# A change to a kernel

A Trainium2 kernel in Tile for eight cores. Each change is traced through the code before it is run; then its result is given, and at the end why.

## The inputs

From the reference program:

~~~python
kernel_name = 'mk_seq_postln_d2_jaxref_r8_e1a34d'
~~~

The reference program's inputs, by name, type and shape, before any split over the cores:

~~~text
L0_attn_x: bfloat16 [2, 512, 256]
L0_attn_Wq: bfloat16 [256, 256]
L0_attn_Wk: bfloat16 [256, 256]
L0_attn_Wv: bfloat16 [256, 256]
L0_attn_Wo: bfloat16 [256, 256]
L0_ffn_SU_ug: bfloat16 [256]
L0_ffn_SU_dp: bfloat16 [1024]
L0_ffn_Wscale_ug: bfloat16 [2048]
L0_ffn_Wscale_dp: bfloat16 [256]
L0_ffn_W_up: bfloat16 [1024, 256]
L0_ffn_W_gate: bfloat16 [1024, 256]
L0_ffn_W_down: bfloat16 [256, 1024]
L1_attn_w_qkv: bfloat16 [3072, 256]
L1_attn_w_out: bfloat16 [256, 2048]
L1_attn_q_norm_w: bfloat16 [64]
L1_attn_k_norm_w: bfloat16 [64]
L1_ffn_w_gate: bfloat16 [1024, 256]
L1_ffn_w_up: bfloat16 [1024, 256]
L1_ffn_w_down: bfloat16 [256, 1024]
~~~

## The kernel

This version passes the check below.

~~~python
import numpy as np
import ml_dtypes
from concourse import mybir
import concourse.bass as bass
BF = mybir.dt.bfloat16
F32 = mybir.dt.float32
I32 = mybir.dt.int32
A = mybir.AluOpType
AF = mybir.ActivationFunctionType
X = mybir.AxisListType.X
def input_shard_spec():
    return {"L0_attn_x": ("core_a", None, None)}
def _hadamard(n):
    h = np.ones((1, 1))
    while h.shape[0] < n:
        h = np.block([[h, h], [h, -h]])
    return h
def _tables():
    p = np.arange(128)
    cols = {}
    cols["ident"] = np.eye(128)
    cols["par"] = None
    cols["cmask"] = None
    cols["sel"] = np.stack([p < 64, p >= 64], 1) * 1.0
    cols["one"] = np.ones((128, 1))
    cols["pad"] = np.zeros((128, 1))
    cols["END1"] = np.zeros((128, 0))
    h = _hadamard(128)
    cols["h1024"] = np.concatenate([h / 32, -h / 32], 1)
    cols["h256"] = np.concatenate([h / 16, -h / 16], 1)
    m0 = []
    for c in range(4):
        q = np.arange(32)
        tok = 4 * q + c
        m0.append((p[:, None] <= tok[None, :]).astype(np.float64))
    cols["cmask"] = np.concatenate(m0, 1)
    i = (4 * np.arange(16)[None, :] + np.arange(4)[:, None]).reshape(-1)
    kp = np.concatenate([i, i + 64])[:, None]
    std = np.where((i[None, :] < kp) & (kp <= i[None, :] + 64), 0.0, -1e30)
    first = np.where(kp <= i[None, :], 0.0, -1e30)
    std2 = np.concatenate([std, std], 1)
    first2 = np.concatenate([first, first], 1)
    cols["wmask0"] = np.concatenate([first2, std2, std2, std2], 1)
    cols["wmask1"] = np.concatenate([std2] * 4, 1)
    par = ((p // 16) % 2)[:, None]
    cols["par"] = np.concatenate([(1 - par) * 0.25, par * 0.25], 1)
    inv = 1.0 / 10000.0 ** (np.arange(0, 64, 2) / 64.0)
    pos = (64 * np.arange(8)[:, None] + i[None, :]).reshape(-1)
    ang = pos[:, None] * inv[None, :]
    cos = np.concatenate([np.cos(ang), np.cos(ang)], 1).reshape(4, 128, 64).transpose(1, 0, 2)
    sin = np.concatenate([np.sin(ang), -np.sin(ang)], 1).reshape(4, 128, 64).transpose(1, 0, 2)
    cols["cos"] = cos.reshape(128, 256)
    cols["sin"] = sin.reshape(128, 256)
    off, at = {}, 0
    for k, v in cols.items():
        off[k] = (at, v.shape[1])
        at += v.shape[1]
    return np.concatenate(list(cols.values()), 1).astype(ml_dtypes.bfloat16), off
def kernel(tc, ins, outs):
    nc = tc.nc
    with (
        nc.allow_low_precision(reason="bf16 activations"),
        tc.sbuf_pool(name="w", bufs=1) as W,
        tc.sbuf_pool(name="r", bufs=3) as R,
        tc.psum_pool(name="pb", bufs=2) as PB,
        tc.psum_pool(name="pm", bufs=3) as PM,
        tc.psum_pool(name="pw", bufs=1) as PW,
        tc.manual_schedule(engines={mybir.EngineType.PE, mybir.EngineType.SP, mybir.EngineType.Pool}),
    ):
        _body(tc, nc, ins, outs[0], W, R, PB, PM, PW)
def _body(tc, nc, ins, out, W, R, PB, PM, PW):
    V, S, G, PE, SP = nc.vector, nc.scalar, nc.gpsimd, nc.tensor, nc.sync
    groups = [list(range(8))]
    def pm(dt=F32, n=512, name="pm"):
        return PM.tile([128, n], dt, name=name, tag="pm")
    def pb(name="pb"):
        return PB.tile([128, 2, 512], F32, name=name, tag="pb")
    wsrc_t = W.tile([128, 512], BF, name="wsrc_t")
    V.memset(wsrc_t[:], 0.0)
    wps = PW.tile([128, 512], F32, name="wps")
    def warm(n, cols=512):
        for _ in range(n):
            PE.matmul(wps[:, 0:cols], lhsT=wsrc_t[:, 0:128], rhs=wsrc_t[:, 0:cols], start=True, stop=True)
    x = ins["L0_attn_x"]
    xT = W.tile([128, 2, 512], BF, name="xT")
    SP.dma_start_transpose(out=xT[:], in_=x[0, :, :])
    def wload(key, rows, cols):
        t = W.tile([128, cols // 128, rows], BF, name="T_" + key)
        SP.dma_start_transpose(out=t[:], in_=ins[key][:, :])
        return t
    tab, off = _tables()
    dtab = nc.inline_tensor(tab)
    n1 = off["END1"][0]
    ct1 = W.tile([128, n1], BF, name="ct1")
    S.dma_start(out=ct1[:], in_=dtab[:, 0:n1])
    rows = W.tile([26, 128], BF, name="rows")
    S.dma_start(out=rows[0:2, :], in_=ins["L0_ffn_SU_ug"].rearrange("(k p) -> k p", p=128))
    S.dma_start(out=rows[2:10, :], in_=ins["L0_ffn_SU_dp"].rearrange("(k p) -> k p", p=128))
    S.dma_start(out=rows[10:26, :], in_=ins["L0_ffn_Wscale_ug"].rearrange("(k p) -> k p", p=128))
    wk = wload("L0_attn_Wk", 256, 256)
    wq = wload("L0_attn_Wq", 256, 256)
    wv = wload("L0_attn_Wv", 256, 256)
    wd0 = wload("L0_ffn_W_down", 256, 1024)
    ct2 = W.tile([128, tab.shape[1] - n1], BF, name="ct2")
    SP.dma_start(out=ct2[:], in_=dtab[:, n1:])
    wo = wload("L0_attn_Wo", 256, 256)
    wg0 = wload("L0_ffn_W_gate", 1024, 256)
    wu0 = wload("L0_ffn_W_up", 1024, 256)
    pid_sp = SP.partition_id()
    wqkv = W.tile([128, 2, 384], BF, name="wqkv")
    wsrc = ins["L1_attn_w_qkv"]
    SP.dma_start_transpose(out=wqkv[:, :, 0:256], in_=wsrc[bass.ds(pid_sp * 256, 256), :])
    SP.dma_start_transpose(out=wqkv[:, :, 256:320], in_=wsrc[bass.ds(pid_sp * 64 + 2048, 64), :])
    SP.dma_start_transpose(out=wqkv[:, :, 320:384], in_=wsrc[bass.ds(pid_sp * 64 + 2560, 64), :])
    wout = wload("L1_attn_w_out", 256, 2048)
    def C(k):
        a, n = off[k]
        if a < n1:
            return ct1[:, a : a + n]
        return ct2[:, a - n1 : a - n1 + n]
    ident = C("ident")
    def row(key, n, name):
        t = W.tile([128, n], BF, name=name)
        G.dma_start(out=t[:], in_=ins[key][:].partition_broadcast(128))
        return t
    ws_d = row("L0_ffn_Wscale_dp", 256, "ws_d")
    qnw = row("L1_attn_q_norm_w", 64, "qnw")
    knw = row("L1_attn_k_norm_w", 64, "knw")
    tenth = W.tile([128, 1], F32, name="tenth")
    V.memset(tenth[:], 0.1)
    neghalf = W.tile([128, 1], F32, name="neghalf")
    V.memset(neghalf[:], -0.5)
    v1 = W.tile([128, 4, 16, 17], BF, name="v1")
    G.memset(v1[:, :, :, 16:17], 1.0)
    wt = W.tile([128, 4, 16, 128], BF, name="wt")
    for j in range(1, 4):
        G.memset(wt[:, j, :, 0 : 32 * j], 0.0)
    va = [W.tile([128, 7, 65], BF, name="va%d" % b) for b in range(2)]
    for b in range(2):
        G.memset(va[b][:, :, 64:65], 1.0)
    pid_v = V.partition_id()
    cpos = V.snap(pid_v % 4)
    warm(9)
    xq = W.tile([128, 2, 128], BF, name="xq")
    V.tensor_copy(xq[:], xT[:].rearrange("p k (q c) -> p k q c", c=4)[:, :, :, bass.ds(cpos, 1)].rearrange("p k q c -> p k (q c)"))
    cmask = W.tile([128, 32], BF, name="cmask")
    V.tensor_copy(cmask[:], ct1[:, bass.ds(cpos * 32 + off["cmask"][0], 32)])
    par = W.tile([128, 2], F32, name="par")
    V.tensor_copy(par[:], C("par"))
    kT = W.tile([128, 2, 512], BF, name="kT")
    for oc in range(2):
        ps = pm()
        for k in range(2):
            PE.matmul(ps[:], lhsT=wk[:, k, 128 * oc : 128 * oc + 128], rhs=xT[:, k, :], start=k == 0, stop=k == 1)
        (S.copy if oc else V.tensor_copy)(kT[:, oc, :], ps[:])
    qbd = W.tile([128, 2, 2, 128], BF, name="qbd")
    ps = pm()
    for oc in range(2):
        for k in range(2):
            PE.matmul(ps[:, 128 * oc : 128 * oc + 128], lhsT=wq[:, k, 128 * oc : 128 * oc + 128], rhs=xq[:, k, :], start=k == 0, stop=k == 1)
    V.tensor_scalar(qbd[:, :, 0, :], ps[:, 0:256].rearrange("p (a q) -> p a q", a=2), par[:, 0:1], None, A.mult)
    S.mul(qbd[:, :, 1, :], ps[:, 0:256].rearrange("p (a q) -> p a q", a=2), par[:, 1:2])
    def vproj(half):
        ps = pm()
        for t in range(2):
            T = 2 * half + t
            for k in range(2):
                PE.matmul(ps[:, 256 * t : 256 * t + 256], lhsT=xT[:, k, 128 * T : 128 * T + 128], rhs=wv[:, k, :], start=k == 0, stop=k == 1)
        (S.copy if half else V.tensor_copy)(
            v1[:, 2 * half : 2 * half + 2, :, 0:16].rearrange("p t h d -> p (t h) d"), ps[:].rearrange("p (h d) -> p h d", d=16)
        )
    def scores(j):
        n = 128 - 32 * j
        for rp in range(2):
            ps = pb()
            for oc in range(2):
                for rr in range(2):
                    r = 2 * rp + rr
                    PE.matmul(
                        ps[:, rr, 2 * oc * n : 2 * oc * n + 2 * n],
                        lhsT=kT[32 * r : 32 * r + 32, oc, 128 * j : 128 * j + 128],
                        rhs=qbd[32 * r : 32 * r + 32, oc, :, 32 * j : 128],
                        start=True, stop=True,
                    )
            dst = wt[:, j, 8 * rp : 8 * rp + 8, 32 * j : 128].rearrange("p (r a) q -> p r a q", r=2)
            src = ps[:, :, 0 : 4 * n].rearrange("p r (a q) -> p r a q", a=4)
            if rp:
                V.tensor_scalar(dst, src, 0.1, 0.0, A.add, A.max)
            else:
                S.activation(dst, src, AF.Relu, bias=tenth[:, 0:1])
            dg = wt[:, j, 8 * rp : 8 * rp + 8, 32 * j : 32 * j + 32]
            (V if rp or j == 3 else G).tensor_tensor(dg, dg, cmask[:, None, :].to_broadcast((128, 8, 32)), A.mult)
    wdp = W.tile([128, 8, 256], BF, name="wdp")
    h1024 = C("h1024")
    def prep(pair):
        ps = pm()
        for t in range(2):
            o = 2 * pair + t
            for k in range(8):
                neg = 128 if bin(o & k).count("1") % 2 else 0
                PE.matmul(ps[:, 256 * t : 256 * t + 256], lhsT=h1024[:, neg : neg + 128], rhs=wd0[:, k, :], start=k == 0, stop=k == 7)
        for t in range(2):
            o = 2 * pair + t
            S.mul(wdp[:, o, :], ps[:, 256 * t : 256 * t + 256], s_all[:, o : o + 1])
            G.tensor_tensor(wdp[:, o, :], wdp[:, o, :], ws_d[:], A.mult)
    scores(0)
    vproj(0)
    vproj(1)
    scores(1)
    rps = pm(BF, 32, "rps")
    PE.transpose(rps[:, 0:26], rows[:], ident[0:26, 0:26])
    cols = W.tile([128, 26], F32, name="cols")
    S.copy(cols[:], rps[:, 0:26])
    su_ug, su_dp, ws_u, ws_g = cols[:, 0:2], cols[:, 2:10], cols[:, 10:18], cols[:, 18:26]
    half_g = W.tile([128, 8], F32, name="half_g")
    G.tensor_scalar(half_g[:], ws_g, 0.5, None, A.mult)
    s_all = W.tile([128, 8], F32, name="s_all")
    G.tensor_tensor(s_all[:], half_g[:], ws_u, A.mult)
    G.tensor_tensor(s_all[:], s_all[:], su_dp, A.mult)
    prep(0)
    scores(2)
    prep(1)
    scores(3)
    prep(2)
    av = pm()
    first = True
    for j in range(4):
        for h in range(16):
            oc, r, e = h // 8, (h // 2) % 4, h % 2
            PE.matmul(
                av[:, 17 * h : 17 * h + 17], lhsT=wt[:, j, 4 * r + 2 * oc + e, :], rhs=v1[:, j, h, :],
                start=first, stop=j == 3, skip_group_check=True,
            )
            first = False
    avv = av[:, 0:272].rearrange("p (h d) -> p h d", d=17)
    den = W.tile([128, 16], F32, name="den")
    V.tensor_scalar(den[:], avv[:, :, 16], 1e-6, None, A.add)
    V.reciprocal(den[:], den[:])
    at = W.tile([128, 16, 16], BF, name="at")
    V.tensor_tensor(at[:], avv[:, :, 0:16], den[:, :, None].to_broadcast((128, 16, 16)), A.mult)
    def transpose256(src, name):
        tp = pm(BF, 256, "tp")
        for k in range(2):
            PE.transpose(tp[:, 128 * k : 128 * k + 128], src[:, 128 * k : 128 * k + 128], ident)
        return tp
    def layernorm(y, name):
        st = R.tile([128, 6], F32, name="st")
        V.bn_stats(st[:], y)
        ag = R.tile([128, 2], F32, name="ag")
        V.bn_aggr(ag[:], st[:])
        ve = R.tile([128, 1], F32, name="ve")
        G.tensor_scalar(ve[:], ag[:, 1:2], 1e-5, None, A.add)
        rstd = R.tile([128, 1], F32, name="rstd")
        G.tensor_tensor(rstd[:], ve[:], neghalf[:], A.pow)
        xn = W.tile([128, 256], BF, name=name)
        V.tensor_scalar(xn[:], y, ag[:, 0:1], rstd[:, 0:1], A.subtract, A.mult)
        return xn
    prep(3)
    tp = transpose256(at[:].rearrange("p h d -> p (h d)"), "atT")
    atT = W.tile([128, 2, 128], BF, name="atT")
    V.tensor_copy(atT[:].rearrange("p k q -> p (k q)"), tp[:])
    y = pm()
    PE.matmul(y[:, 0:128], lhsT=xq[:, 0, :], rhs=ident, start=True, stop=False, skip_group_check=True)
    PE.matmul(y[:, 128:256], lhsT=xq[:, 1, :], rhs=ident, start=False, stop=False, skip_group_check=True)
    for k in range(2):
        PE.matmul(y[:, 0:256], lhsT=atT[:, k, :], rhs=wo[:, k, :], start=False, stop=k == 1, skip_group_check=True)
    warm(7)
    x1 = layernorm(y[:, 0:256], "x1")
    rc = W.tile([128, 4, 5, 64], BF, name="rc")
    rs = W.tile([128, 4, 5, 64], BF, name="rs")
    def rope_tables():
        for dst, k in ((rc, "cos"), (rs, "sin")):
            src = C(k).rearrange("p (t d) -> p t d", d=64)
            for h in range(5):
                w = qnw if h < 4 else knw
                G.tensor_tensor(dst[:, :, h, :], src, w[:, None, :].to_broadcast((128, 4, 64)), A.mult)
    tp = transpose256(x1[:], "x1T")
    x1s = W.tile([128, 2, 128], BF, name="x1s")
    V.tensor_scalar(x1s[:, 0, :], tp[:, 0:128], su_ug[:, 0:1], None, A.mult)
    S.mul(x1s[:, 1, :], tp[:, 128:256], su_ug[:, 1:2])
    h256 = C("h256")
    ps = pm()
    for o in range(2):
        for k in range(2):
            neg = 128 if (o and k) else 0
            PE.matmul(ps[:, 128 * o : 128 * o + 128], lhsT=h256[:, neg : neg + 128], rhs=x1s[:, k, :], start=k == 0, stop=k == 1)
    zT = W.tile([128, 2, 128], BF, name="zT")
    V.tensor_copy(zT[:, 0, :], ps[:, 0:128])
    S.copy(zT[:, 1, :], ps[:, 128:256])
    rope_tables()
    def ffn(wg, wu, wd, rhs, res, scaled, name):
        h = W.tile([128, 8, 128], BF, name=name)
        y = pm()[:, 0:256]
        PE.matmul(y[:], lhsT=ident, rhs=res[:], start=True, stop=False)
        for half in range(2):
            gu = pb()
            g, u = gu[:, 0, :], gu[:, 1, :]
            for w, ps in ((wg, g), (wu, u)):
                for i in range(4):
                    o = 128 * (4 * half + i)
                    for k in range(2):
                        PE.matmul(ps[:, 128 * i : 128 * i + 128], lhsT=w[:, k, o : o + 128], rhs=rhs[:, k, :], start=k == 0, stop=k == 1)
            t = R.tile([128, 512], F32, name="tanh")
            if scaled:
                for i in range(4):
                    S.activation(t[:, 128 * i : 128 * i + 128], g[:, 128 * i : 128 * i + 128], AF.Tanh, scale=half_g[:, 4 * half + i : 4 * half + i + 1])
            else:
                S.activation(t[:], g, AF.Tanh, scale=0.5)
            a = R.tile([128, 512], F32, name="silu")
            V.scalar_tensor_tensor(a[:], t[:], 1.0, g, A.add, A.mult)
            hh = h[:, 4 * half : 4 * half + 4, :].rearrange("p a q -> p (a q)")
            if scaled:
                V.tensor_tensor(hh, u, a[:], A.mult)
            else:
                V.scalar_tensor_tensor(hh, u, 0.5, a[:], A.mult, A.mult)
        warm(2)
        for k in range(4):
            PE.matmul(y[:], lhsT=h[:, k, :], rhs=wd[:, k, :], start=False, stop=False)
        warm(2)
        for k in range(4, 8):
            PE.matmul(y[:], lhsT=h[:, k, :], rhs=wd[:, k, :], start=False, stop=k == 7)
        warm(7)
        return y[:]
    x2 = layernorm(ffn(wg0, wu0, wdp, zT, x1, True, "h0"), "x2")
    tp = transpose256(x2[:], "x2T")
    x2T = W.tile([128, 2, 128], BF, name="x2T")
    V.tensor_copy(x2T[:].rearrange("p k q -> p (k q)"), tp[:])
    warm(10)
    x2a = W.tile([128, 8, 2, 128], BF, name="x2a")
    with tc.collective(replica_groups=groups, shared_outs=[x2a[:]], sems=1) as cc:
        cc.remote_dma_broadcast_einops(x2a[:], x2T[:], remote_sem=cc.sems[0], repeat="R p k f -> S p R k f")
        cc.wait_inc(cc.sems[0], 16, acquire=[x2a[:]])
    wg1 = wload("L1_ffn_w_gate", 1024, 256)
    wu1 = wload("L1_ffn_w_up", 1024, 256)
    wd1 = wload("L1_ffn_w_down", 256, 1024)
    xv = x2a[:].rearrange("p r k (m i) -> p r k m i", i=16)
    xc = W.tile([128, 2, 2, 512], BF, name="xc")
    for b in range(2):
        for k in range(2):
            eng = S.copy if (b, k) == (0, 1) else (G.tensor_copy if (b, k) == (1, 1) else V.tensor_copy)
            eng(xc[:, k, b, :].rearrange("p (m c i) -> p c m i", c=4, i=16), xv[:, 4 * b : 4 * b + 4, k, :, :])
    snd = W.tile([128, 8, 2, 8, 16], BF, name="snd")
    rrs, qks, tiles, sqs = [], [], {}, {}
    def p1(b):
        sq = W.tile([128, 3, 512], BF, name="sq%d" % b)
        ps = pb()
        pk = pm()
        for ch in range(3):
            dst, mm = (ps[:, ch, :], 128) if ch < 2 else (pk[0:64, :], 64)
            for k in range(2):
                PE.matmul(dst, lhsT=wqkv[:, k, 128 * ch : 128 * ch + mm], rhs=xc[:, k, b, :], start=k == 0, stop=k == 1)
        S.activation(sq[:, 0:2, :], ps[:], AF.Square)
        S.activation(sq[0:64, 2, :], pk[0:64, :], AF.Square)
        sqs[b] = sq
    def p2(b):
        sq = sqs[b]
        ps = pm()
        for T in range(4):
            t = slice(128 * T, 128 * T + 128)
            for ch in range(2):
                PE.matmul(ps[:, 5 * T + 2 * ch : 5 * T + 2 * ch + 2], lhsT=sq[:, ch, t], rhs=C("sel"), start=True, stop=True)
            PE.matmul(ps[:, 5 * T + 4 : 5 * T + 5], lhsT=sq[0:64, 2, t], rhs=C("one")[0:64, :], start=True, stop=True)
        ve = W.tile([128, 20], F32, name="ve%d" % b)
        V.tensor_scalar(ve[:], ps[:, 0:20], 1.0 / 64, 1e-6, A.mult, A.add)
        rr = W.tile([128, 20], F32, name="rr%d" % b)
        V.tensor_scalar(rr[:].bitcast(I32), ve[:].bitcast(I32), -0.5, 1597463007.0, A.mult, A.add)
        for _ in range(3):
            t1 = R.tile([128, 20], F32, name="nt")
            V.tensor_tensor(t1[:], rr[:], rr[:], A.mult)
            V.scalar_tensor_tensor(t1[:], t1[:], -0.5, ve[:], A.mult, A.mult)
            V.scalar_tensor_tensor(rr[:], t1[:], 1.5, rr[:], A.add, A.mult)
        rrs.append(rr)
        qks.append(W.tile([128, 3, 512], BF, name="qk%d" % b))
    def p3(n):
        b, T = divmod(n, 4)
        ps = pm()
        for k in range(2):
            PE.matmul(ps[:, 0:384], lhsT=xc[:, k, b, 128 * T : 128 * T + 128], rhs=wqkv[:, k, :], start=k == 0, stop=k == 1)
        qn = R.tile([128, 5, 64], BF, name="qn")
        V.tensor_tensor(qn[:], ps[:, 0:320].rearrange("p (h d) -> p h d", d=64), rrs[b][:, 5 * T : 5 * T + 5, None].to_broadcast((128, 5, 64)), A.mult)
        S.copy(va[b][:, T, 0:64], ps[:, 320:384])
        ta = R.tile([128, 5, 64], BF, name="ta")
        V.tensor_tensor(ta[:], qn[:], rc[:, T, :, :], A.mult)
        tb = R.tile([128, 5, 64], BF, name="tb")
        for hf in range(2):
            V.tensor_tensor(tb[:, :, 32 - 32 * hf : 64 - 32 * hf], qn[:, :, 32 * hf : 32 * hf + 32], rs[:, T, :, 32 * hf : 32 * hf + 32], A.mult)
        G.tensor_tensor(ta[:], ta[:], tb[:], A.add)
        tiles[n] = ta
    def vshift(b):
        ps = pm()
        for T in range(3):
            for k in range(2):
                PE.matmul(ps[:, 64 * T : 64 * T + 64], lhsT=xc[:, k, b, 128 * T + 64 : 128 * T + 192], rhs=wqkv[:, k, 320:384], start=k == 0, stop=k == 1)
        S.copy(va[b][:, 4:7, 0:64], ps[:, 0:192].rearrange("p (t d) -> p t d", d=64))
    def p4(n):
        b, T = divmod(n, 4)
        t = tiles.pop(n)
        ps = pm(BF, 384, "tqk")
        for h in range(2):
            PE.transpose(ps[:, 128 * h : 128 * h + 128], t[:, 2 * h : 2 * h + 2, :].rearrange("p h d -> p (h d)"), ident)
        for h in range(2):
            PE.transpose(ps[64 * h : 64 * h + 64, 256:384], t[:, 4, :], ident)
        S.copy(qks[b][:, :, 128 * T : 128 * T + 128], ps[:].rearrange("p (a q) -> p a q", a=3))
    pts, ons = {}, {}
    def sc(n):
        b, quad = divmod(n, 2)
        qk = qks[b]
        ps = pb()
        msk = C("wmask%d" % quad)
        for hp in range(2):
            PE.matmul(ps[:, hp, :], lhsT=ident, rhs=msk, start=True, stop=False, skip_group_check=True)
        for mm in range(4):
            for hp in range(2):
                m = 4 * quad + mm
                k0 = max(64 * (m - 1), 0)
                PE.matmul(
                    ps[:, hp, 128 * mm : 128 * mm + 128],
                    lhsT=qk[64 * hp : 64 * hp + 64, 2, k0 : k0 + 128],
                    rhs=qk[64 * hp : 64 * hp + 64, 0:2, 64 * m : 64 * m + 64],
                    start=False, stop=True, skip_group_check=True,
                )
        pt = R.tile([128, 2, 512], BF, name="pt")
        S.activation(pt[:], ps[:], AF.Exp, scale=0.125)
        pts[n] = pt
    def pv(n):
        b, quad = divmod(n, 2)
        pt = pts.pop(n)
        o = pb()
        for hp in range(2):
            for mm in range(4):
                m = 4 * quad + mm
                win = 0 if m == 0 else ((m - 1) // 2 if m % 2 else 4 + (m - 2) // 2)
                PE.matmul(o[:, hp, 65 * mm : 65 * mm + 65], lhsT=pt[:, hp, 128 * mm : 128 * mm + 128], rhs=va[b][:, win, :], start=True, stop=True)
        ov = o[:, :, 0:260].rearrange("p a (m d) -> p a m d", d=65)
        rd = R.tile([128, 2, 4], F32, name="rd")
        V.reciprocal(rd[:], ov[:, :, :, 64])
        on = R.tile([128, 4, 2, 64], BF, name="on")
        for hp in range(2):
            V.tensor_tensor(on[:, :, hp, :], ov[:, hp, :, 0:64], rd[:, hp, :, None].to_broadcast((128, 4, 64)), A.mult)
        ons[n] = on
    def tr(n):
        b, quad = divmod(n, 2)
        on = ons.pop(n)
        tp = pm(BF, 512, "otp")
        for mm in range(4):
            PE.transpose(tp[:, 128 * mm : 128 * mm + 128], on[:, mm, :, :].rearrange("p a d -> p (a d)"), ident)
        tv = tp[:].rearrange("p (m h c i) -> p h m c i", m=4, h=2, c=4)
        for h in range(2):
            S.copy(snd[:, 4 * b : 4 * b + 4, h, 4 * quad : 4 * quad + 4, :].rearrange("p c m i -> p m c i"), tv[:, h])
    p1(0)
    p1(1)
    p2(0)
    p2(1)
    p3(0)
    p3(1)
    p3(2)
    p4(0)
    p3(3)
    p4(1)
    p3(4)
    p4(2)
    p3(5)
    vshift(0)
    p4(3)
    p3(6)
    sc(0)
    p4(4)
    p3(7)
    sc(1)
    p4(5)
    vshift(1)
    pv(0)
    p4(6)
    tr(0)
    pv(1)
    p4(7)
    sc(2)
    tr(1)
    sc(3)
    pv(2)
    tr(2)
    pv(3)
    tr(3)
    warm(8)
    rcv = W.tile([128, 8, 2, 128], BF, name="rcv")
    with tc.collective(replica_groups=groups, shared_outs=[rcv[:]], sems=1) as cc:
        cc.remote_dma_broadcast_einops(
            rcv[:].rearrange("p r h q -> p r (h q)"), snd[:].rearrange("p s h m i -> p s (h m i)"),
            remote_sem=cc.sems[0], rearrange="R P S F -> S P R F",
        )
        cc.wait_inc(cc.sems[0], 16, acquire=[rcv[:]])
    y = pm()
    PE.matmul(y[:, 0:256], lhsT=ident, rhs=x2[:], start=True, stop=False)
    for r in range(8):
        for h in range(2):
            PE.matmul(y[:, 0:256], lhsT=rcv[:, r, h, :], rhs=wout[:, 2 * r + h, :], start=False, stop=(r == 7 and h == 1))
    warm(7)
    x3 = layernorm(y[:, 0:256], "x3")
    tp = transpose256(x3[:], "x3T")
    x3T = W.tile([128, 2, 128], BF, name="x3T")
    V.tensor_copy(x3T[:].rearrange("p k q -> p (k q)"), tp[:])
    x4 = layernorm(ffn(wg1, wu1, wd1, x3T, x3, False, "h1"), "x4")
    fin = W.tile([128, 8, 256], BF, name="fin")
    with tc.collective(replica_groups=groups, shared_outs=[fin[:]], sems=1) as cc:
        cc.remote_dma_broadcast_einops(fin[:], x4[:], remote_sem=cc.sems[0], repeat="R p f -> S p R f")
        cc.wait_inc(cc.sems[0], 16, acquire=[fin[:]])
    for b in range(2):
        (S if b else SP).dma_start(
            out=out[b].rearrange("(p c) d -> p (c d)", c=4),
            in_=fin[:, 4 * b : 4 * b + 4, :].rearrange("p c d -> p (c d)"),
        )
~~~

## The check

Each version is built for the chip and then run in the instruction-level simulator with its race detector on. The run must end, and the outputs must be finite and agree with the reference within bounds. A version can fail by a data race, a semaphore race, a deadlock, NaN or inf, wrong values, a read of memory that it has not written, or a refusal by the build. The simulator fills memory that was never written with NaN and refuses most reads of bytes that still belong to an earlier tile. Tile gives a tile its slot at its first write; tiles of one tag take their slots in the order in which the code first writes them, while other ready work may be reordered; a deadlock over slots is found when the kernel is built. The race detector takes semaphore waits and drains, with what follows from them, as order. Queue order serves between TensorE's matmuls and transposes, except in the row-tile case below; on another engine it does not order a compute instruction's write after an earlier compute instruction's read, whatever the distance. It also counts as data races, when nothing orders them, two engines on one PSUM bank and 32-partition quadrant, reads included; two matmuls from different row tiles of one tiling mode into one bank and quadrant; and two Pool instructions in which different Q7 cores both read or both write the same 16 partitions, the cores being counted from each operand's start partition. A wait on an engine's compute instruction covers its earlier compute instructions. Most reads of SBUF or PSUM bytes last written under another tensor's name are refused, padding included.

## Change 1, to the kernel above

~~~diff
--- before.py
+++ after.py
@@ -34,28 +34,22 @@
         tok = 4 * q + c
         m0.append((p[:, None] <= tok[None, :]).astype(np.float64))
     cols["cmask"] = np.concatenate(m0, 1)
-    i = (4 * np.arange(16)[None, :] + np.arange(4)[:, None]).reshape(-1)
-    kp = np.concatenate([i, i + 64])[:, None]
-    std = np.where((i[None, :] < kp) & (kp <= i[None, :] + 64), 0.0, -1e30)
-    first = np.where(kp <= i[None, :], 0.0, -1e30)
-    std2 = np.concatenate([std, std], 1)
-    first2 = np.concatenate([first, first], 1)
-    cols["wmask0"] = np.concatenate([first2, std2, std2, std2], 1)
-    cols["wmask1"] = np.concatenate([std2] * 4, 1)
+    kp, i = np.arange(128)[:, None], np.arange(64)[None, :]
+    std = np.where((i < kp) & (kp <= i + 64), 0.0, -1e30)
+    first = np.where((64 <= kp) & (kp <= i + 64), 0.0, -1e30)
+    cols["wmask"] = np.concatenate([first, std, std, std, std], 1)
     par = ((p // 16) % 2)[:, None]
     cols["par"] = np.concatenate([(1 - par) * 0.25, par * 0.25], 1)
-    inv = 1.0 / 10000.0 ** (np.arange(0, 64, 2) / 64.0)
-    pos = (64 * np.arange(8)[:, None] + i[None, :]).reshape(-1)
-    ang = pos[:, None] * inv[None, :]
-    cos = np.concatenate([np.cos(ang), np.cos(ang)], 1).reshape(4, 128, 64).transpose(1, 0, 2)
-    sin = np.concatenate([np.sin(ang), -np.sin(ang)], 1).reshape(4, 128, 64).transpose(1, 0, 2)
-    cols["cos"] = cos.reshape(128, 256)
-    cols["sin"] = sin.reshape(128, 256)
     off, at = {}, 0
     for k, v in cols.items():
         off[k] = (at, v.shape[1])
         at += v.shape[1]
     return np.concatenate(list(cols.values()), 1).astype(ml_dtypes.bfloat16), off
+def _rope_rows():
+    inv = 1.0 / 10000.0 ** (np.arange(0, 64, 2) / 64.0)
+    ang = np.arange(-64, 512)[:, None] * inv[None, :]
+    t = np.concatenate([np.cos(ang), np.cos(ang), np.sin(ang), -np.sin(ang)], 1)
+    return t.astype(ml_dtypes.bfloat16)
 def kernel(tc, ins, outs):
     nc = tc.nc
     with (
@@ -77,7 +71,7 @@
         return PB.tile([128, 2, 512], F32, name=name, tag="pb")
     wsrc_t = W.tile([128, 512], BF, name="wsrc_t")
     V.memset(wsrc_t[:], 0.0)
-    wps = PW.tile([128, 512], F32, name="wps")
+    wps = PW.tile([128, 512], F32, name="wps", tag="wps")
     def warm(n, cols=512):
         for _ in range(n):
             PE.matmul(wps[:, 0:cols], lhsT=wsrc_t[:, 0:128], rhs=wsrc_t[:, 0:cols], start=True, stop=True)
@@ -107,12 +101,13 @@
     wg0 = wload("L0_ffn_W_gate", 1024, 256)
     wu0 = wload("L0_ffn_W_up", 1024, 256)
     pid_sp = SP.partition_id()
-    wqkv = W.tile([128, 2, 384], BF, name="wqkv")
-    wsrc = ins["L1_attn_w_qkv"]
-    SP.dma_start_transpose(out=wqkv[:, :, 0:256], in_=wsrc[bass.ds(pid_sp * 256, 256), :])
-    SP.dma_start_transpose(out=wqkv[:, :, 256:320], in_=wsrc[bass.ds(pid_sp * 64 + 2048, 64), :])
-    SP.dma_start_transpose(out=wqkv[:, :, 320:384], in_=wsrc[bass.ds(pid_sp * 64 + 2560, 64), :])
-    wout = wload("L1_attn_w_out", 256, 2048)
+    c_sp = SP.snap(pid_sp % 4)
+    dtr = nc.inline_tensor(_rope_rows())
+    rtab = W.tile([128, 2, 128], BF, name="rtab")
+    SP.dma_start(out=rtab[:, 0, :], in_=dtr[bass.ds(c_sp * 128 + 64, 128), :])
+    for hf in range(2):
+        SP.dma_start(out=rtab[64 * hf : 64 * hf + 64, 1, :], in_=dtr[bass.ds(c_sp * 128, 64), :])
+    wqkv = wload("L1_attn_w_qkv", 3072, 256)
     def C(k):
         a, n = off[k]
         if a < n1:
@@ -128,6 +123,7 @@
     knw = row("L1_attn_k_norm_w", 64, "knw")
     tenth = W.tile([128, 1], F32, name="tenth")
     V.memset(tenth[:], 0.1)
+    SAFE = False
     neghalf = W.tile([128, 1], F32, name="neghalf")
     V.memset(neghalf[:], -0.5)
     v1 = W.tile([128, 4, 16, 17], BF, name="v1")
@@ -135,9 +131,11 @@
     wt = W.tile([128, 4, 16, 128], BF, name="wt")
     for j in range(1, 4):
         G.memset(wt[:, j, :, 0 : 32 * j], 0.0)
-    va = [W.tile([128, 7, 65], BF, name="va%d" % b) for b in range(2)]
-    for b in range(2):
-        G.memset(va[b][:, :, 64:65], 1.0)
+    vt = [W.tile([128, 8, 65], BF, name="vt%d" % t) for t in range(2)]
+    for t in range(2):
+        G.memset(vt[t][:, :, 64:65], 1.0)
+    x2p = W.tile([128, 2176], BF, name="x2p")
+    G.memset(x2p[:, 0:16], 0.0)
     pid_v = V.partition_id()
     cpos = V.snap(pid_v % 4)
     warm(9)
@@ -147,6 +145,8 @@
     V.tensor_copy(cmask[:], ct1[:, bass.ds(cpos * 32 + off["cmask"][0], 32)])
     par = W.tile([128, 2], F32, name="par")
     V.tensor_copy(par[:], C("par"))
+    wm = off["wmask"][0] - n1
+    masks = W.tile([128, 2, 8, 64], BF, name="masks")
     kT = W.tile([128, 2, 512], BF, name="kT")
     for oc in range(2):
         ps = pm()
@@ -248,13 +248,15 @@
         V.bn_stats(st[:], y)
         ag = R.tile([128, 2], F32, name="ag")
         V.bn_aggr(ag[:], st[:])
+        rstd = R.tile([128, 1], F32, name="rstd")
         ve = R.tile([128, 1], F32, name="ve")
         G.tensor_scalar(ve[:], ag[:, 1:2], 1e-5, None, A.add)
-        rstd = R.tile([128, 1], F32, name="rstd")
         G.tensor_tensor(rstd[:], ve[:], neghalf[:], A.pow)
         xn = W.tile([128, 256], BF, name=name)
         V.tensor_scalar(xn[:], y, ag[:, 0:1], rstd[:, 0:1], A.subtract, A.mult)
         return xn
+    V.tensor_copy(masks[:, 0], ct2[:, None, bass.ds(cpos * 64 + wm, 64)].to_broadcast((128, 8, 64)))
+    V.tensor_copy(masks[:, 1], C("wmask")[:, None, 256:320].to_broadcast((128, 8, 64)))
     prep(3)
     tp = transpose256(at[:].rearrange("p h d -> p (h d)"), "atT")
     atT = W.tile([128, 2, 128], BF, name="atT")
@@ -266,14 +268,16 @@
         PE.matmul(y[:, 0:256], lhsT=atT[:, k, :], rhs=wo[:, k, :], start=False, stop=k == 1, skip_group_check=True)
     warm(7)
     x1 = layernorm(y[:, 0:256], "x1")
-    rc = W.tile([128, 4, 5, 64], BF, name="rc")
-    rs = W.tile([128, 4, 5, 64], BF, name="rs")
+    rq = W.tile([128, 2, 64], BF, name="rq")
+    rk = W.tile([128, 2, 12, 64], BF, name="rk")
     def rope_tables():
-        for dst, k in ((rc, "cos"), (rs, "sin")):
-            src = C(k).rearrange("p (t d) -> p t d", d=64)
-            for h in range(5):
-                w = qnw if h < 4 else knw
-                G.tensor_tensor(dst[:, :, h, :], src, w[:, None, :].to_broadcast((128, 4, 64)), A.mult)
+        for cs in range(2):
+            own, ahead = rtab[:, 0, 64 * cs : 64 * cs + 64], rtab[:, 1, 64 * cs : 64 * cs + 64]
+            G.tensor_tensor(rq[:, cs, :], own, qnw[:], A.mult)
+            G.tensor_tensor(rk[:, cs, 0, :], own, knw[:], A.mult)
+            G.tensor_tensor(rk[:, cs, 8, :], ahead, knw[:], A.mult)
+            G.tensor_copy(rk[:, cs, 1:8, :], rk[:, cs, 0:1, :].to_broadcast((128, 7, 64)))
+            G.tensor_copy(rk[:, cs, 9:12, :], rk[:, cs, 8:9, :].to_broadcast((128, 3, 64)))
     tp = transpose256(x1[:], "x1T")
     x1s = W.tile([128, 2, 128], BF, name="x1s")
     V.tensor_scalar(x1s[:, 0, :], tp[:, 0:128], su_ug[:, 0:1], None, A.mult)
@@ -321,191 +325,246 @@
             PE.matmul(y[:], lhsT=h[:, k, :], rhs=wd[:, k, :], start=False, stop=k == 7)
         warm(7)
         return y[:]
+    x2a = x2p[:, 16:2064].rearrange("p (r k f) -> p r k f", r=8, k=2)
+    gather = tc.collective(replica_groups=groups, shared_outs=[x2a], sems=1)
+    cc = gather.__enter__()
     x2 = layernorm(ffn(wg0, wu0, wdp, zT, x1, True, "h0"), "x2")
     tp = transpose256(x2[:], "x2T")
     x2T = W.tile([128, 2, 128], BF, name="x2T")
     V.tensor_copy(x2T[:].rearrange("p k q -> p (k q)"), tp[:])
     warm(10)
-    x2a = W.tile([128, 8, 2, 128], BF, name="x2a")
-    with tc.collective(replica_groups=groups, shared_outs=[x2a[:]], sems=1) as cc:
-        cc.remote_dma_broadcast_einops(x2a[:], x2T[:], remote_sem=cc.sems[0], repeat="R p k f -> S p R k f")
-        cc.wait_inc(cc.sems[0], 16, acquire=[x2a[:]])
+    cc.remote_dma_broadcast_einops(x2a, x2T[:], remote_sem=cc.sems[0], repeat="R p k f -> S p R k f")
+    cc.wait_inc(cc.sems[0], 16, acquire=[x2a])
+    gather.__exit__(None, None, None)
+    wout = wload("L1_attn_w_out", 256, 2048)
     wg1 = wload("L1_ffn_w_gate", 1024, 256)
     wu1 = wload("L1_ffn_w_up", 1024, 256)
     wd1 = wload("L1_ffn_w_down", 256, 1024)
-    xv = x2a[:].rearrange("p r k (m i) -> p r k m i", i=16)
-    xc = W.tile([128, 2, 2, 512], BF, name="xc")
-    for b in range(2):
+    x2c = W.tile([128, 2, 192], BF, name="x2c")
+    pid_s = S.partition_id()
+    for k, eng, at in ((0, V, V.snap((pid_v // 4) * 1024 + cpos * 32)), (1, S, S.snap((pid_s // 4) * 1024 + (pid_s % 4) * 32))):
+        src = x2p[:, bass.ds(at, 1024)].rearrange("p (c k f) -> p c k f", c=4, k=2)[:, :, k, 0:48]
+        (eng.tensor_copy if eng is V else eng.copy)(x2c[:, k, :].rearrange("p (q c) -> p c q", c=4), src)
+    OWN, KEYS, VALS = slice(64, 192), 2048, 2560
+    def l1_attention(safe):
+        ss = {}
+        kq, qs = {}, {}
+        qkT = W.tile([128, 4, 704], BF, name="qkT")
+        oT = W.tile([128, 4, 4, 2, 64], BF, name="oT")
+        sqk = W.tile([128, 4, 192], BF, name="sqk")
+        def squares_k():
+            ps = pb()
+            for ch in range(4):
+                for k in range(2):
+                    PE.matmul(
+                        ps[:, ch // 2, 192 * (ch % 2) : 192 * (ch % 2) + 192], lhsT=wqkv[:, k, KEYS + 128 * ch : KEYS + 128 * ch + 128],
+                        rhs=x2c[:, k, :], start=k == 0, stop=k == 1,
+                    )
+            S.activation(sqk[:].rearrange("p (a b) t -> p a (b t)", a=2), ps[:, :, 0:384], AF.Square)
+        def squares_q(g):
+            sq = R.tile([128, 4, 128], BF, name="sq")
+            ps = pm()
+            for ch in range(4):
+                for k in range(2):
+                    o = 512 * g + 128 * ch
+                    PE.matmul(ps[:, 128 * ch : 128 * ch + 128], lhsT=wqkv[:, k, o : o + 128], rhs=x2c[:, k, OWN], start=k == 0, stop=k == 1)
+            S.activation(sq[:].rearrange("p a t -> p (a t)"), ps[:], AF.Square)
+            qs[g] = sq
+        def sums_k(ps):
+            sel = C("sel")
+            for ch in range(4):
+                PE.matmul(ps[:, 2 * ch : 2 * ch + 2], lhsT=sqk[:, ch, OWN], rhs=sel, start=True, stop=True)
+            for ch in range(4):
+                o = 64 * (ch // 2)
+                PE.matmul(ps[o : o + 64, 8 + 2 * (ch % 2) : 10 + 2 * (ch % 2)], lhsT=sqk[:, ch, 0:64], rhs=sel, start=True, stop=True)
+        def sums_q(ps, g, at):
+            for ch in range(4):
+                PE.matmul(ps[:, at + 2 * ch : at + 2 * ch + 2], lhsT=qs[g][:, ch, :], rhs=C("sel"), start=True, stop=True)
+        def rsqrt(ps, n, name):
+            ve = W.tile([128, n], F32, name="ve" + name)
+            V.tensor_scalar(ve[:], ps[:, 0:n], 1.0 / 64, 1e-6, A.mult, A.add)
+            rr = W.tile([128, n], F32, name="rr" + name)
+            V.tensor_scalar(rr[:].bitcast(I32), ve[:].bitcast(I32), -0.5, 1597463007.0, A.mult, A.add)
+            for _ in range(2):
+                t1 = R.tile([128, n], F32, name="nt" + name)
+                V.tensor_tensor(t1[:], rr[:], rr[:], A.mult)
+                V.scalar_tensor_tensor(t1[:], t1[:], -0.5, ve[:], A.mult, A.mult)
+                V.scalar_tensor_tensor(rr[:], t1[:], 1.5, rr[:], A.add, A.mult)
+            return rr
+        def proj_k():
+            ps = pb()
+            for k in range(2):
+                PE.matmul(ps[:, 0, :], lhsT=x2c[:, k, OWN], rhs=wqkv[:, k, KEYS : KEYS + 512], start=k == 0, stop=k == 1)
+            for k in range(2):
+                for hf in range(2):
+                    o = KEYS + 256 * hf
+                    PE.matmul(
+                        ps[64 * hf : 64 * hf + 64, 1, 0:256], lhsT=x2c[:, k, 0:64], rhs=wqkv[:, k, o : o + 256],
+                        start=k == 0, stop=k == 1, skip_group_check=True,
+                    )
+            return ps
+        def rope(dst, src, cos, sin, n, name):
+            ta = R.tile([128, n, 64], BF, name="ta" + name)
+            V.tensor_tensor(ta[:], src[:], cos, A.mult)
+            tb = R.tile([128, n, 64], BF, name="tb" + name)
+            for hf in range(2):
+                V.tensor_tensor(tb[:, :, 32 - 32 * hf : 64 - 32 * hf], src[:, :, 32 * hf : 32 * hf + 32], sin[:, :, 32 * hf : 32 * hf + 32], A.mult)
+            return ta, tb
+        def rope_k(ps, rr):
+            kn = W.tile([128, 12, 64], BF, name="kn")
+            V.tensor_tensor(
+                kn[:], ps[:].rearrange("p a f -> p (a f)")[:, 0:768].rearrange("p (h d) -> p h d", d=64),
+                rr[:, 0:12, None].to_broadcast((128, 12, 64)), A.mult,
+            )
+            ta, tb = rope(None, kn, rk[:, 0], rk[:, 1], 12, "k")
+            ko = W.tile([128, 12, 64], BF, name="ko")
+            V.tensor_tensor(ko[:], ta[:], tb[:], A.add)
+            kq["k"] = ko
+        def proj_q(g):
+            ps = pm()
+            for k in range(2):
+                PE.matmul(ps[:], lhsT=x2c[:, k, OWN], rhs=wqkv[:, k, 512 * g : 512 * g + 512], start=k == 0, stop=k == 1)
+            return ps
+        def rope_q(g, ps, rr):
+            qn = R.tile([128, 8, 64], BF, name="qn")
+            V.tensor_tensor(qn[:], ps[:].rearrange("p (h d) -> p h d", d=64), rr[:, :, None].to_broadcast((128, 8, 64)), A.mult)
+            ta, tb = rope(None, qn, rq[:, 0:1, :].to_broadcast((128, 8, 64)), rq[:, 1:2, :].to_broadcast((128, 8, 64)), 8, "q")
+            qo = R.tile([128, 4, 2, 64], BF, name="qo")
+            dst = qo[:].rearrange("p (b a) h d -> p h a b d", b=2)
+            av, bv = (t[:].rearrange("p (h a b) d -> p h a b d", h=2, a=2) for t in (ta, tb))
+            for hp in range(2):
+                G.tensor_tensor(dst[:, hp], av[:, hp], bv[:, hp], A.add)
+            kq[g] = qo
+        def turn(g):
+            ps = pm(BF, 704, "tqk")
+            ko, qo = kq["k"], kq[g]
+            hf = 64 * (g // 2)
+            PE.transpose(
+                ps[:, 512:576], ko[hf : hf + 64, 8 + 2 * (g % 2) : 10 + 2 * (g % 2), :].rearrange("p h d -> p (h d)"), ident[hf : hf + 64, hf : hf + 64]
+            )
+            PE.transpose(ps[:, 576:704], ko[:, 2 * g : 2 * g + 2, :].rearrange("p h d -> p (h d)"), ident)
+            for s in range(4):
+                PE.transpose(ps[:, 128 * s : 128 * s + 128], qo[:, s, :, :].rearrange("p h d -> p (h d)"), ident)
+            S.copy(qkT[:, g, :], ps[:])
+        def values(t):
+            ps = pm()
+            for k in range(2):
+                PE.matmul(ps[:], lhsT=x2c[:, k, 64 * t : 64 * t + 128], rhs=wqkv[:, k, VALS : VALS + 512], start=k == 0, stop=k == 1)
+            S.copy(vt[t][:, :, 0:64], ps[:].rearrange("p (h d) -> p h d", d=64))
+        pts, ons = {}, {}
+        def scores1(g):
+            ps = pb()
+            for t in range(2):
+                PE.matmul(ps[:, t, :], lhsT=ident, rhs=masks[:, t, :, :].rearrange("p a q -> p (a q)"), start=True, stop=False, skip_group_check=True)
+            qv = qkT[:, g, 0:512].rearrange("p (s q) -> p s q", s=4)
+            for t in range(2):
+                for hp in range(2):
+                    part = slice(64 * hp, 64 * hp + 64)
+                    PE.matmul(
+                        ps[:, t, 256 * hp : 256 * hp + 256], lhsT=qkT[part, g, 512 + 64 * t : 640 + 64 * t], rhs=qv[part, :, 64 * t : 64 * t + 64],
+                        start=False, stop=True, skip_group_check=True,
+                    )
+            if safe:
+                raw = R.tile([128, 2, 512], BF, name="raw")
+                S.copy(raw[:], ps[:])
+                for t in range(2):
+                    tp = pm(BF, 512, "tsc")
+                    for i in range(4):
+                        PE.transpose(tp[:, 128 * i : 128 * i + 128], raw[:, t, 128 * i : 128 * i + 128], ident)
+                    mx = R.tile([128, 4], F32, name="mx")
+                    V.tensor_reduce(mx[:], tp[:].rearrange("p (a k) -> p a k", a=4), X, A.max)
+                    neg = R.tile([128, 4, 128], BF, name="neg")
+                    V.tensor_scalar(neg[:], mx[:, :, None].to_broadcast((128, 4, 128)), -1.0, None, A.mult)
+                    for i in range(4):
+                        PE.matmul(ps[:, t, 128 * i : 128 * i + 128], lhsT=neg[:, i, :], rhs=ident, start=False, stop=True, skip_group_check=True)
+            pt = R.tile([128, 2, 512], BF, name="pt")
+            S.activation(pt[:], ps[:], AF.Exp, scale=0.125)
+            pts[g] = pt
+        def mix(g):
+            pt = pts.pop(g)
+            o = pb()
+            for t in range(2):
+                for a in range(4):
+                    PE.matmul(o[:, t, 65 * a : 65 * a + 65], lhsT=pt[:, t, 128 * a : 128 * a + 128], rhs=vt[t][:, 2 * g + a // 2, :], start=True, stop=True)
+            ov = o[:, :, 0:260].rearrange("p t (a d) -> p t a d", d=65)
+            rd = R.tile([128, 2, 4], F32, name="rd")
+            V.reciprocal(rd[:], ov[:, :, :, 64])
+            on = R.tile([128, 2, 4, 64], BF, name="on")
+            V.tensor_tensor(on[:], ov[:, :, :, 0:64], rd[:, :, :, None].to_broadcast((128, 2, 4, 64)), A.mult)
+            ons[g] = on
+        def back(g):
+            on = ons.pop(g)
+            tp = pm(BF, 512, "otp")
+            for t in range(2):
+                for hp in range(2):
+                    o = 256 * t + 128 * hp
+                    PE.transpose(tp[:, o : o + 128], on[:, t, 2 * hp : 2 * hp + 2, :].rearrange("p a d -> p (a d)"), ident)
+            S.copy(oT[:, g].rearrange("p c t q -> p t c q"), tp[:].rearrange("p (t c q) -> p t c q", t=2, c=4))
+        y = PW.tile([128, 512], F32, name="l1y", tag="wps")[:, 0:256]
+        def out_proj(g):
+            for c in range(4):
+                PE.matmul(
+                    y, lhsT=oT[:, g, c].rearrange("p t q -> p (t q)"), rhs=wout[:, 4 * g + c, :],
+                    start=False, stop=(g == 3 and c == 3), skip_group_check=True,
+                )
+        squares_k()
+        squares_q(0)
+        squares_q(1)
+        pk = proj_k()
+        psA = pm()
+        sums_k(psA)
+        sums_q(psA, 0, 12)
+        rA = rsqrt(psA, 20, "A")
+        rope_k(pk, rA)
+        q0 = proj_q(0)
+        squares_q(2)
+        rope_q(0, q0, rA[:, 12:20])
+        psB = pm()
+        squares_q(3)
+        for g in range(1, 4):
+            sums_q(psB, g, 8 * g - 8)
+        rB = rsqrt(psB, 24, "B")
+        q1 = proj_q(1)
+        rope_q(1, q1, rB[:, 0:8])
+        values(0)
+        values(1)
+        turn(0)
+        q2 = proj_q(2)
+        rope_q(2, q2, rB[:, 8:16])
         for k in range(2):
-            eng = S.copy if (b, k) == (0, 1) else (G.tensor_copy if (b, k) == (1, 1) else V.tensor_copy)
-            eng(xc[:, k, b, :].rearrange("p (m c i) -> p c m i", c=4, i=16), xv[:, 4 * b : 4 * b + 4, k, :, :])
-    snd = W.tile([128, 8, 2, 8, 16], BF, name="snd")
-    rrs, qks, tiles, sqs = [], [], {}, {}
-    def p1(b):
-        sq = W.tile([128, 3, 512], BF, name="sq%d" % b)
-        ps = pb()
-        pk = pm()
-        for ch in range(3):
-            dst, mm = (ps[:, ch, :], 128) if ch < 2 else (pk[0:64, :], 64)
-            for k in range(2):
-                PE.matmul(dst, lhsT=wqkv[:, k, 128 * ch : 128 * ch + mm], rhs=xc[:, k, b, :], start=k == 0, stop=k == 1)
-        S.activation(sq[:, 0:2, :], ps[:], AF.Square)
-        S.activation(sq[0:64, 2, :], pk[0:64, :], AF.Square)
-        sqs[b] = sq
-    def p2(b):
-        sq = sqs[b]
-        ps = pm()
-        for T in range(4):
-            t = slice(128 * T, 128 * T + 128)
-            for ch in range(2):
-                PE.matmul(ps[:, 5 * T + 2 * ch : 5 * T + 2 * ch + 2], lhsT=sq[:, ch, t], rhs=C("sel"), start=True, stop=True)
-            PE.matmul(ps[:, 5 * T + 4 : 5 * T + 5], lhsT=sq[0:64, 2, t], rhs=C("one")[0:64, :], start=True, stop=True)
-        ve = W.tile([128, 20], F32, name="ve%d" % b)
-        V.tensor_scalar(ve[:], ps[:, 0:20], 1.0 / 64, 1e-6, A.mult, A.add)
-        rr = W.tile([128, 20], F32, name="rr%d" % b)
-        V.tensor_scalar(rr[:].bitcast(I32), ve[:].bitcast(I32), -0.5, 1597463007.0, A.mult, A.add)
-        for _ in range(3):
-            t1 = R.tile([128, 20], F32, name="nt")
-            V.tensor_tensor(t1[:], rr[:], rr[:], A.mult)
-            V.scalar_tensor_tensor(t1[:], t1[:], -0.5, ve[:], A.mult, A.mult)
-            V.scalar_tensor_tensor(rr[:], t1[:], 1.5, rr[:], A.add, A.mult)
-        rrs.append(rr)
-        qks.append(W.tile([128, 3, 512], BF, name="qk%d" % b))
-    def p3(n):
-        b, T = divmod(n, 4)
-        ps = pm()
-        for k in range(2):
-            PE.matmul(ps[:, 0:384], lhsT=xc[:, k, b, 128 * T : 128 * T + 128], rhs=wqkv[:, k, :], start=k == 0, stop=k == 1)
-        qn = R.tile([128, 5, 64], BF, name="qn")
-        V.tensor_tensor(qn[:], ps[:, 0:320].rearrange("p (h d) -> p h d", d=64), rrs[b][:, 5 * T : 5 * T + 5, None].to_broadcast((128, 5, 64)), A.mult)
-        S.copy(va[b][:, T, 0:64], ps[:, 320:384])
-        ta = R.tile([128, 5, 64], BF, name="ta")
-        V.tensor_tensor(ta[:], qn[:], rc[:, T, :, :], A.mult)
-        tb = R.tile([128, 5, 64], BF, name="tb")
-        for hf in range(2):
-            V.tensor_tensor(tb[:, :, 32 - 32 * hf : 64 - 32 * hf], qn[:, :, 32 * hf : 32 * hf + 32], rs[:, T, :, 32 * hf : 32 * hf + 32], A.mult)
-        G.tensor_tensor(ta[:], ta[:], tb[:], A.add)
-        tiles[n] = ta
-    def vshift(b):
-        ps = pm()
-        for T in range(3):
-            for k in range(2):
-                PE.matmul(ps[:, 64 * T : 64 * T + 64], lhsT=xc[:, k, b, 128 * T + 64 : 128 * T + 192], rhs=wqkv[:, k, 320:384], start=k == 0, stop=k == 1)
-        S.copy(va[b][:, 4:7, 0:64], ps[:, 0:192].rearrange("p (t d) -> p t d", d=64))
-    def p4(n):
-        b, T = divmod(n, 4)
-        t = tiles.pop(n)
-        ps = pm(BF, 384, "tqk")
-        for h in range(2):
-            PE.transpose(ps[:, 128 * h : 128 * h + 128], t[:, 2 * h : 2 * h + 2, :].rearrange("p h d -> p (h d)"), ident)
-        for h in range(2):
-            PE.transpose(ps[64 * h : 64 * h + 64, 256:384], t[:, 4, :], ident)
-        S.copy(qks[b][:, :, 128 * T : 128 * T + 128], ps[:].rearrange("p (a q) -> p a q", a=3))
-    pts, ons = {}, {}
-    def sc(n):
-        b, quad = divmod(n, 2)
-        qk = qks[b]
-        ps = pb()
-        msk = C("wmask%d" % quad)
-        for hp in range(2):
-            PE.matmul(ps[:, hp, :], lhsT=ident, rhs=msk, start=True, stop=False, skip_group_check=True)
-        for mm in range(4):
-            for hp in range(2):
-                m = 4 * quad + mm
-                k0 = max(64 * (m - 1), 0)
-                PE.matmul(
-                    ps[:, hp, 128 * mm : 128 * mm + 128],
-                    lhsT=qk[64 * hp : 64 * hp + 64, 2, k0 : k0 + 128],
-                    rhs=qk[64 * hp : 64 * hp + 64, 0:2, 64 * m : 64 * m + 64],
-                    start=False, stop=True, skip_group_check=True,
-                )
-        pt = R.tile([128, 2, 512], BF, name="pt")
-        S.activation(pt[:], ps[:], AF.Exp, scale=0.125)
-        pts[n] = pt
-    def pv(n):
-        b, quad = divmod(n, 2)
-        pt = pts.pop(n)
-        o = pb()
-        for hp in range(2):
-            for mm in range(4):
-                m = 4 * quad + mm
-                win = 0 if m == 0 else ((m - 1) // 2 if m % 2 else 4 + (m - 2) // 2)
-                PE.matmul(o[:, hp, 65 * mm : 65 * mm + 65], lhsT=pt[:, hp, 128 * mm : 128 * mm + 128], rhs=va[b][:, win, :], start=True, stop=True)
-        ov = o[:, :, 0:260].rearrange("p a (m d) -> p a m d", d=65)
-        rd = R.tile([128, 2, 4], F32, name="rd")
-        V.reciprocal(rd[:], ov[:, :, :, 64])
-        on = R.tile([128, 4, 2, 64], BF, name="on")
-        for hp in range(2):
-            V.tensor_tensor(on[:, :, hp, :], ov[:, hp, :, 0:64], rd[:, hp, :, None].to_broadcast((128, 4, 64)), A.mult)
-        ons[n] = on
-    def tr(n):
-        b, quad = divmod(n, 2)
-        on = ons.pop(n)
-        tp = pm(BF, 512, "otp")
-        for mm in range(4):
-            PE.transpose(tp[:, 128 * mm : 128 * mm + 128], on[:, mm, :, :].rearrange("p a d -> p (a d)"), ident)
-        tv = tp[:].rearrange("p (m h c i) -> p h m c i", m=4, h=2, c=4)
-        for h in range(2):
-            S.copy(snd[:, 4 * b : 4 * b + 4, h, 4 * quad : 4 * quad + 4, :].rearrange("p c m i -> p m c i"), tv[:, h])
-    p1(0)
-    p1(1)
-    p2(0)
-    p2(1)
-    p3(0)
-    p3(1)
-    p3(2)
-    p4(0)
-    p3(3)
-    p4(1)
-    p3(4)
-    p4(2)
-    p3(5)
-    vshift(0)
-    p4(3)
-    p3(6)
-    sc(0)
-    p4(4)
-    p3(7)
-    sc(1)
-    p4(5)
-    vshift(1)
-    pv(0)
-    p4(6)
-    tr(0)
-    pv(1)
-    p4(7)
-    sc(2)
-    tr(1)
-    sc(3)
-    pv(2)
-    tr(2)
-    pv(3)
-    tr(3)
-    warm(8)
-    rcv = W.tile([128, 8, 2, 128], BF, name="rcv")
-    with tc.collective(replica_groups=groups, shared_outs=[rcv[:]], sems=1) as cc:
-        cc.remote_dma_broadcast_einops(
-            rcv[:].rearrange("p r h q -> p r (h q)"), snd[:].rearrange("p s h m i -> p s (h m i)"),
-            remote_sem=cc.sems[0], rearrange="R P S F -> S P R F",
-        )
-        cc.wait_inc(cc.sems[0], 16, acquire=[rcv[:]])
-    y = pm()
-    PE.matmul(y[:, 0:256], lhsT=ident, rhs=x2[:], start=True, stop=False)
-    for r in range(8):
-        for h in range(2):
-            PE.matmul(y[:, 0:256], lhsT=rcv[:, r, h, :], rhs=wout[:, 2 * r + h, :], start=False, stop=(r == 7 and h == 1))
-    warm(7)
-    x3 = layernorm(y[:, 0:256], "x3")
+            PE.matmul(y[:, 128 * k : 128 * k + 128], lhsT=x2c[:, k, OWN], rhs=ident, start=k == 0, stop=False, skip_group_check=True)
+        scores1(0)
+        turn(1)
+        q3 = proj_q(3)
+        rope_q(3, q3, rB[:, 16:24])
+        mix(0)
+        scores1(1)
+        turn(2)
+        back(0)
+        mix(1)
+        scores1(2)
+        out_proj(0)
+        turn(3)
+        back(1)
+        mix(2)
+        scores1(3)
+        out_proj(1)
+        back(2)
+        mix(3)
+        out_proj(2)
+        back(3)
+        out_proj(3)
+        return y
+    y = l1_attention(SAFE)
+    x3 = layernorm(y, "x3")
     tp = transpose256(x3[:], "x3T")
     x3T = W.tile([128, 2, 128], BF, name="x3T")
     V.tensor_copy(x3T[:].rearrange("p k q -> p (k q)"), tp[:])
-    x4 = layernorm(ffn(wg1, wu1, wd1, x3T, x3, False, "h1"), "x4")
+    y = ffn(wg1, wu1, wd1, x3T, x3, False, "h1")
     fin = W.tile([128, 8, 256], BF, name="fin")
     with tc.collective(replica_groups=groups, shared_outs=[fin[:]], sems=1) as cc:
+        x4 = layernorm(y, "x4")
         cc.remote_dma_broadcast_einops(fin[:], x4[:], remote_sem=cc.sems[0], repeat="R p f -> S p R f")
         cc.wait_inc(cc.sems[0], 16, acquire=[fin[:]])
     for b in range(2):
-        (S if b else SP).dma_start(
-            out=out[b].rearrange("(p c) d -> p (c d)", c=4),
-            in_=fin[:, 4 * b : 4 * b + 4, :].rearrange("p c d -> p (c d)"),
-        )
+        (S if b else SP).dma_start(out=out[b].rearrange("(r p) d -> p r d", p=128), in_=fin[:, 4 * b : 4 * b + 4, :])
~~~

### Trace

1. Hunks in the diff's order.
 a. `_tables`: `wmask` becomes five 64-column blocks. The cos/sin columns leave and `_rope_rows` gives 576 rows of 128.
 b. `wps` gains `tag="wps"` in pool `PW` (bufs=1).
 c. `wqkv` is loaded whole, [128, 2, 3072]. `rtab` is loaded by `SP.dma_start` at offsets from `c_sp`, and `wout` moves later.
 d. `SAFE = False`. `va` becomes `vt`, two [128, 8, 65] tiles. `x2p` [128, 2176] gets a zeroed pad in 0:16.
 e. `masks` [128, 2, 8, 64] is filled from `ct2`, and `rstd` is declared before `ve`.
 f. `rq`/`rk` replace `rc`/`rs`.
 g. The gather collective is entered before the first FFN and writes `x2p[:, 16:2064]`. `x2c` [128, 2, 192] is cut out of it.
 h. `l1_attention` replaces p1..tr and the second exchange. It uses pools `PB`, `PM`, `R` and a `PW` tile `l1y` with tag `wps`.
 i. `x4` moves inside the last collective, and the output DMA is re-laid.

2. Masks. Local key `kp` 0..127 of window t is token 64t+kp of the 192. Query i of half t sits at 64t+64+i. Causality is kp <= i+64 and the window is i < kp, which is `std`. On core position 0, keys 0..63 do not exist, hence `64 <= kp` in `first`. `cpos * 64` picks block 0 (`first`) for cpos 0 and `std` for 1..3, and 256:320 is `std`. `wmask` follows `END1`, so `off - n1` lies inside `ct2`. Correct.

3. Rope rows. Row r holds position r-64. Own rows start at 128c+64, so position 128c; for c=3 they end at 448+128 = 576, the last row. The ahead rows start at 128c, positions 128c-64.., and go to both partition halves. `tb[32:64]` takes q[0:32]*sin and `tb[0:32]` takes q[32:64]*(-sin), with the norm weight at the source index, as before. All of `rk` is written: slots 0, 8, 1:8 and 9:12. Each Pool copy stays within its own partitions. No fault.

4. Does `x2c` read unwritten columns of `x2p`? Offset `at = 1024*(pid//4) + 32*cpos`, then + 256c + 128k + 0..47.
 - pid 0, k=0, c=0 reads 0..47: the pad 0..15 is memset and the rest gathered.
 - pid 0, k=1 reads 128..175, where the first 16 are feature-half-0 data: finite, and masked by `first`.
 - pid 7: at = 1120, last column 1120+768+128+47 = 2063, the last gathered one.
 - The slice bound 1120+1024 = 2144 is under 2176. Token order is q*4+c from 128*cpos-64. Closed.

5. Heads. `proj_k` puts own keys at columns 0..511 and ahead keys of heads 4hf..4hf+3 on half hf at 512..767. `sums_k` writes `8 + 2*(ch % 2)` on half `ch // 2`, which agrees. `turn(g)` takes `hf = 64*(g//2)` and ahead slot 8+2(g%2), that is heads 2g and 2g+1, which agrees with own slots 2g, 2g+1. `rsqrt` A reads 20 columns: 8 + 4 + 8 written. B reads 24, written by g=1..3. Each is complete.

6. Slots in `R`, bufs=3. `sq` has four tiles. The fourth (`squares_q(3)`) needs the first back, and its last reader `sums_q(psA, 0, 12)` stands earlier on PE. `psB = pm()` comes before `squares_q(3)`, but its first write is later, so it takes its slot then. No cycle there. PSUM banks: 2*2 + 3 + 1 = 8, and `pm(BF, 704)` is 1408 bytes, inside one bank.

7. The `wps` tag. `PW` has bufs=1, so `wps` and `l1y` share one slot. Writers of `wps` are `PE.matmul(wps[:, 0:cols], ...)` in `warm`. The first is `warm(9)` near the start, before `l1y`, so `wps` holds the slot.
 `l1y` is first written by `PE.matmul(y[:, 128 * k : 128 * k + 128], lhsT=x2c[:, k, OWN], rhs=ident, ...)`, after `rope_q(2, ...)`. It needs the slot, hence the release of `wps`.
 Is `wps` finished by then? `l1_attention` calls no `warm`. After it comes `y = ffn(wg1, wu1, wd1, x3T, x3, False, "h1")`, and the body of `ffn` holds `warm(2)`, `warm(2)`, `warm(7)` with no condition on `scaled`. These 11 matmuls write the same `wps` object; no second `wps` tile is requested.
 A tile is released after all its accessors, so the release of `wps` follows the last `warm(7)` of the second FFN. PE is among the engines of `tc.manual_schedule`, so it keeps code order: `l1y`'s matmul stands before those warm matmuls. The cycle: `l1y` write waits for the `wps` release; the release waits for the late `warm(7)`; that stands behind the `l1y` write on PE.
 A data cycle exists too: the second FFN's matmuls need x3, which needs `l1y`, although `warm` itself reads only `wsrc_t`. The cycle does not depend on timing.

8. `scores1` banks. For each t the loop writes `ps[:, t, 256 * hp : 256 * hp + 256]` with `lhsT=qkT[part, ...]`, `part` = 0:64 then 64:128. These are row tiles 0 and 64 of one tiling mode, both into bank t over all four quadrants, back to back. The earlier `sc` wrote `ps[:, hp, ...]`, one bank per row tile, and `scores` uses `ps[:, rr, ...]` likewise. The Trainium skill's PSUM page says different row tiles cannot access one bank at the same time and that software must keep them apart. Queue order on PE is not enough here, and nothing sits between hp=0 and hp=1. This is a data race, met only if the kernel gets built and run.

9. Remaining places. `mix` has K=128 operands, and `vt[t]` has its ones column memset and its rest copied by `values`. `oT` is fully written by `back(g)` before `out_proj(g)`. `l1y` starts its bank with `start=k == 0` on the first residual matmul and has the same quadrants throughout. The output `out[b]` as "(r p) d" matches 128 consecutive tokens per core. How `gather.__enter__` acts when entered early is not printed, so nothing rests on it.

10. Weighing. Step 7 is a slot cycle, certain on every schedule and found when the kernel is built, before any matmul runs. Step 8 would be a race in the simulator and so comes second. The forecast is a slot deadlock between `wps` and `l1y`.

Verdict before the run: it deadlocks (chance of passing: 3 in 100).

### Result

The version deadlocked.

~~~text
concourse.bass_interp.DeadlockException: Deadlock detected!
Tile l1y_610 (needed by I-786, InstMatmult from kernel.py::535) is waiting for a slot of tag 'wps' of pool 'pw' (bufs=1); all of that tag's slots are held by wps_113.
If the tiles on a line above must be live at the same time, raise bufs= for their tag or give some of them another tag.
Core 0, ins I-787, InstMatmult from kernel.py::535 deadlocked waiting for instruction I-786, InstMatmult from kernel.py::535 to start in instruction I-787
Core 0, ins I-789, InstMatmult from kernel.py::458 deadlocked waiting for instruction I-787, InstMatmult from kernel.py::535 to start in instruction I-789
Core 0, ins I-790, InstMatmult from kernel.py::458 deadlocked waiting for instruction I-789, InstMatmult from kernel.py::458 to start in instruction I-790
Core 0, ins I-791, InstMatmult from kernel.py::463 deadlocked waiting for instruction I-790, InstMatmult from kernel.py::458 to start in instruction I-791
Core 0, ins I-791, InstMatmult from kernel.py::463 deadlocked waiting for instruction I-789, InstMatmult from kernel.py::458 to start in instruction I-791
Core 0, ins I-792, InstMatmult from kernel.py::463 deadlocked waiting for instruction I-791, InstMatmult from kernel.py::463 to start in instruction I-792
Core 0, ins I-793, InstMatmult from kernel.py::463 deadlocked waiting for instruction I-792, InstMatmult from kernels/tile_own_1
~~~

## Why change 1 failed

Another version passed the same check. Against the failing version (the hunks that bear on the fault; 4 others are left out):

~~~diff
--- before.py
+++ after.py
@@ -71,10 +71,10 @@
         return PB.tile([128, 2, 512], F32, name=name, tag="pb")
     wsrc_t = W.tile([128, 512], BF, name="wsrc_t")
     V.memset(wsrc_t[:], 0.0)
-    wps = PW.tile([128, 512], F32, name="wps", tag="wps")
+    spare = [PW.tile([128, 512], F32, name="wps", tag="wps")]
     def warm(n, cols=512):
         for _ in range(n):
-            PE.matmul(wps[:, 0:cols], lhsT=wsrc_t[:, 0:128], rhs=wsrc_t[:, 0:cols], start=True, stop=True)
+            PE.matmul(spare[-1][:, 0:cols], lhsT=wsrc_t[:, 0:128], rhs=wsrc_t[:, 0:cols], start=True, stop=True)
     x = ins["L0_attn_x"]
     xT = W.tile([128, 2, 512], BF, name="xT")
     SP.dma_start_transpose(out=xT[:], in_=x[0, :, :])
@@ -556,6 +556,8 @@
         out_proj(3)
         return y
     y = l1_attention(SAFE)
+    spare.append(pm(name="wps1"))
+    warm(6)
     x3 = layernorm(y, "x3")
     tp = transpose256(x3[:], "x3T")
     x3T = W.tile([128, 2, 128], BF, name="x3T")
~~~

Pool `pw` has `bufs=1`, and the change gives `wps` and the new tile `l1y` the same `tag="wps"`, so they share one slot. `warm(9)` near the start writes `wps` first and takes the slot. The first write of `l1y` is `PE.matmul(y[:, 128 * k : 128 * k + 128], ...)` inside `l1_attention`. It needs `wps` released, and a tile is released only after all its accessors.

The second `ffn` still calls `warm(2)`, `warm(2)`, `warm(7)` on the same `wps` object. PE is under `tc.manual_schedule`, so those matmuls stand behind the `l1y` write, which waits for them. The message names this wait: `l1y_610` needed by I-786, slot held by `wps_113`; the chain of PE instructions behind I-786 follows from it.

The repair makes `warm` write `spare[-1]` and, after `l1_attention`, does `spare.append(pm(name="wps1"))`. The old `wps` then has its last accessor before the `l1y` write, so the slot frees. This cures the cycle. In the kernel before the change `wps` was the only tile of `PW`.

The deciding rule is that Tile frees a tag's slot only after its tile's last accessor; the message shows the slot still held by `wps_113`.

On a chip. The build stops while the instructions are being ordered, so no program exists and nothing reaches a chip.

The trace in hindsight. Step 7 decided it: one slot, `wps` still written by the later `warm` calls, PE in code order. Its 11 matmuls recount as 2+2+7. One aside in it is false: it adds that a data cycle exists too. `warm` reads only `wsrc_t`, so the late `warm` matmuls need nothing from `l1y`, and only PE's code order closes the cycle.

Step 8 named a second fault, two row tiles (`part` 0:64 and 64:128) writing one bank `t`. The deadlock came first, so it was not run here. The hunks printed from the passing version do not touch `scores1`, and 4 others are left out, so its pass neither proves nor refutes step 8. It bears out steps 2 to 5 only as far as those other hunks leave their lines alone. Step 9 left `gather.__enter__` unprinted and rested nothing on it.

To carry over. When a new tile is put on the tag of a `bufs=1` tile, find the last access of the old tile through every helper that captures it: a call after the new tile's first write, on the same engine as that write and with that engine kept in code order, makes a slot cycle.
